# A change to a kernel

A Trainium2 kernel in Tile for eight cores. Each change is traced through the code before it is run; then its result is given, and at the end why.

## The reference

~~~python
import numpy as np
import jax
import jax.numpy as jnp
def _softmax(x, axis=-1):
    return jax.nn.softmax(x, axis=axis)
def _gelu(x):
    return jax.nn.gelu(x, approximate=True)
def _silu(x):
    return jax.nn.silu(x)
def _sigmoid(x):
    return jax.nn.sigmoid(x)
def _layernorm(x, axis=-1, eps=1e-05):
    m = jnp.mean(x, axis=axis, keepdims=True)
    v = jnp.var(x, axis=axis, keepdims=True)
    return (x - m) / jnp.sqrt(v + eps)
def _scatter_add(tgt, idx, src, axis=0):
    return tgt.at[idx].add(src)
def _segment_sum(src, seg, n):
    return jax.ops.segment_sum(src, seg, n)
kernel_name = 'mk_seq_postln_d1_jaxref_r8_642313'
def setup_float32(seed: int=0):
    np.random.seed(seed)
    _w = jnp.asarray
    def _L0_attn_setup():
        import jax, jax.numpy as jnp
        import numpy as np
        D_MODEL = 128
        NUM_HEADS = 16
        HEAD_DIM = D_MODEL // NUM_HEADS
        ALPHA = 1.0
        key = jax.random.key(0)
        ks = jax.random.split(key, 9)
        B, T, D = (2, 256, D_MODEL)
        s = 1.0 / np.sqrt(D)
        inp = {'x': jax.random.normal(ks[0], (B, T, D), dtype=jnp.float32), 'Wq': jax.random.uniform(ks[1], (D, D), jnp.float32, -s, s), 'bq': jax.random.uniform(ks[2], (D,), jnp.float32, -s, s), 'Wk': jax.random.uniform(ks[3], (D, D), jnp.float32, -s, s), 'bk': jax.random.uniform(ks[4], (D,), jnp.float32, -s, s), 'Wv': jax.random.uniform(ks[5], (D, D), jnp.float32, -s, s), 'bv': jax.random.uniform(ks[6], (D,), jnp.float32, -s, s), 'Wo': jax.random.uniform(ks[7], (D, D), jnp.float32, -s, s), 'bo': jax.random.uniform(ks[8], (D,), jnp.float32, -s, s)}
        return inp
    _L0_attn_in = _L0_attn_setup()
    def _L0_ffn_setup():
        import jax, jax.numpy as jnp
        import numpy as np
        D_IN, D_HID = (128, 512)
        def _ternary(key, shape):
            return jax.random.randint(key, shape, -1, 2).astype(jnp.float32)
        def _tlin(x, w, s):
            return jnp.einsum('bsi,oi->bso', x, w) * s
        key = jax.random.key(0)
        ks = jax.random.split(key, 12)
        inv = lambda fan: 1.0 / np.sqrt(fan).astype(np.float32)
        return {'x': jax.random.normal(ks[0], (4, 256, D_IN), dtype=jnp.float32), 'w1_w': _ternary(ks[1], (D_HID, D_IN)), 'w1_s': jax.random.uniform(ks[2], (D_HID,), dtype=jnp.float32) * inv(D_IN), 'w2_w': _ternary(ks[3], (D_HID, D_IN)), 'w2_s': jax.random.uniform(ks[4], (D_HID,), dtype=jnp.float32) * inv(D_IN), 'h1_w': _ternary(ks[5], (D_HID, D_HID)), 'h1_s': jax.random.uniform(ks[6], (D_HID,), dtype=jnp.float32) * inv(D_HID), 'h2_w': _ternary(ks[7], (D_HID, D_HID)), 'h2_s': jax.random.uniform(ks[8], (D_HID,), dtype=jnp.float32) * inv(D_HID), 'w3_w': _ternary(ks[9], (D_IN, D_HID)), 'w3_s': jax.random.uniform(ks[10], (D_IN,), dtype=jnp.float32) * inv(D_HID)}
    _L0_ffn_in = _L0_ffn_setup()
    _d = {'L0_attn_x': _L0_attn_in['x'], 'L0_attn_Wq': _L0_attn_in['Wq'], 'L0_attn_bq': _L0_attn_in['bq'], 'L0_attn_Wk': _L0_attn_in['Wk'], 'L0_attn_bk': _L0_attn_in['bk'], 'L0_attn_Wv': _L0_attn_in['Wv'], 'L0_attn_bv': _L0_attn_in['bv'], 'L0_attn_Wo': _L0_attn_in['Wo'], 'L0_attn_bo': _L0_attn_in['bo'], 'L0_ffn_w1_w': _L0_ffn_in['w1_w'], 'L0_ffn_w1_s': _L0_ffn_in['w1_s'], 'L0_ffn_w2_w': _L0_ffn_in['w2_w'], 'L0_ffn_w2_s': _L0_ffn_in['w2_s'], 'L0_ffn_h1_w': _L0_ffn_in['h1_w'], 'L0_ffn_h1_s': _L0_ffn_in['h1_s'], 'L0_ffn_h2_w': _L0_ffn_in['h2_w'], 'L0_ffn_h2_s': _L0_ffn_in['h2_s'], 'L0_ffn_w3_w': _L0_ffn_in['w3_w'], 'L0_ffn_w3_s': _L0_ffn_in['w3_s']}
    _x0 = _d['L0_attn_x']
    _d['L0_attn_x'] = jax.random.normal(jax.random.fold_in(jax.random.key(0), 1), (32, 256, 128), dtype=_x0.dtype)
    del _x0
    return _d
def reference_float32(L0_attn_x, L0_attn_Wq, L0_attn_bq, L0_attn_Wk, L0_attn_bk, L0_attn_Wv, L0_attn_bv, L0_attn_Wo, L0_attn_bo, L0_ffn_w1_w, L0_ffn_w1_s, L0_ffn_w2_w, L0_ffn_w2_s, L0_ffn_h1_w, L0_ffn_h1_s, L0_ffn_h2_w, L0_ffn_h2_s, L0_ffn_w3_w, L0_ffn_w3_s):
    def _L0_attn_ref(x, Wq, bq, Wk, bk, Wv, bv, Wo, bo):
        import jax, jax.numpy as jnp
        import numpy as np
        D_MODEL = 128
        NUM_HEADS = 16
        HEAD_DIM = D_MODEL // NUM_HEADS
        ALPHA = 1.0
        B, T, D = x.shape
        H, hd = (NUM_HEADS, HEAD_DIM)
        def split_heads(y):
            return y.reshape(B, T, H, hd).transpose(0, 2, 1, 3)
        Q = split_heads(x @ Wq.T + bq)
        K = split_heads(x @ Wk.T + bk)
        V = split_heads(x @ Wv.T + bv)
        scores = jnp.einsum('bhid,bhjd->bhij', Q, K) / jnp.sqrt(jnp.float32(hd))
        t = jnp.arange(T)
        delta = t[:, None] - t[None, :]
        causal_mask = delta < 0
        decay = jnp.where(causal_mask, 0.0, -delta.astype(jnp.float32) ** ALPHA)
        scores = jnp.where(causal_mask, -jnp.inf, scores) + decay
        attn = jax.nn.softmax(scores, axis=-1)
        out = jnp.einsum('bhij,bhjd->bhid', attn, V)
        out = out.transpose(0, 2, 1, 3).reshape(B, T, D)
        return out @ Wo.T + bo
    def _L0_ffn_ref(x, w1_w, w1_s, w2_w, w2_s, h1_w, h1_s, h2_w, h2_s, w3_w, w3_s):
        import jax, jax.numpy as jnp
        import numpy as np
        D_IN, D_HID = (128, 512)
        def _ternary(key, shape):
            return jax.random.randint(key, shape, -1, 2).astype(jnp.float32)
        def _tlin(x, w, s):
            return jnp.einsum('bsi,oi->bso', x, w) * s
        h = jax.nn.silu(_tlin(x, w1_w, w1_s)) * _tlin(x, w2_w, w2_s)
        h = jax.nn.gelu(_tlin(h, h1_w, h1_s), approximate=False)
        h = jax.nn.gelu(_tlin(h, h2_w, h2_s), approximate=False)
        return _tlin(h, w3_w, w3_s)
    x = L0_attn_x
    x = _layernorm(x + _L0_attn_ref(x, L0_attn_Wq, L0_attn_bq, L0_attn_Wk, L0_attn_bk, L0_attn_Wv, L0_attn_bv, L0_attn_Wo, L0_attn_bo), axis=-1)
    x = _layernorm(x + _L0_ffn_ref(x, L0_ffn_w1_w, L0_ffn_w1_s, L0_ffn_w2_w, L0_ffn_w2_s, L0_ffn_h1_w, L0_ffn_h1_s, L0_ffn_h2_w, L0_ffn_h2_s, L0_ffn_w3_w, L0_ffn_w3_s), axis=-1)
    return x
_drawn_inputs = setup_float32
def setup_float32(seed=0):
    import zlib
    import numpy as np
    out = dict(_drawn_inputs(seed))
    spreads = {}
    factors = {'L0_attn_bq': 8.0,
     'L0_attn_bk': 8.0,
     'L0_ffn_w1_w': 8.0,
     'L0_ffn_w1_s': 8.0,
     'L0_ffn_w2_w': 8.0,
     'L0_ffn_w2_s': 8.0,
     'L0_ffn_h1_w': 8.0,
     'L0_ffn_h1_s': 8.0,
     'L0_ffn_h2_w': 8.0,
     'L0_ffn_h2_s': 8.0,
     'L0_ffn_w3_w': 8.0,
     'L0_ffn_w3_s': 8.0}
    for name, (base, spread) in spreads.items():
        noise = np.random.default_rng([zlib.crc32(name.encode()), seed]).standard_normal(out[name].shape)
        drawn = base * np.exp(spread * noise) if base else spread * noise
        out[name] = jnp.asarray(drawn.astype(out[name].dtype))
    for name, factor in factors.items():
        out[name] = (out[name] * factor).astype(out[name].dtype)
    return out
def setup_inputs():
    return {k: jnp.asarray(v).astype(jnp.bfloat16) for k, v in setup_float32(0).items()}
def reference(**inputs):
    out = reference_float32(**{k: v.astype(jnp.float32) for k, v in inputs.items()})
    return jax.tree.map(lambda v: v.astype(jnp.bfloat16), out)
~~~

## The kernel

This version passes the check below. Lines that stand in the diff are not repeated here, as marked.

~~~python
# ... lines 1 to 3 stand in the diff
import concourse.tile as tile
from concourse import mybir
BF = mybir.dt.bfloat16
F32 = mybir.dt.float32
# ... lines 8 to 14 stand in the diff
    ident = np.eye(128, dtype=np.float32)
    cen = ident - 1.0 / 128.0
    place = np.zeros((128, 2, 128), np.float32)
    for g in range(2):
        for r in range(4):
            for c in range(16):
                place[64 * g + 16 * r + c, g, 32 * r + c] = 1.0
    pos = np.arange(256, dtype=np.float32)
    xq = np.zeros((128, 256), np.float32)
    xk = np.zeros((128, 256), np.float32)
    for r in range(4):
        xq[32 * r + 16] = 1.0
        xk[32 * r + 16] = pos
        xq[32 * r + 17] = -pos
        xk[32 * r + 17] = 1.0
    msk = np.zeros((128, 2), np.float32)
# ... lines 31 to 299 stand in the diff
~~~

## The check

Each version is built for the chip and then run in the instruction-level simulator with its race detector on. The run must end, and the outputs must be finite and agree with the reference within bounds. A version can fail by a data race, a semaphore race, a deadlock, NaN or inf, wrong values, a read of memory that it has not written, or a refusal by the build. The simulator fills memory that was never written with NaN and refuses most reads of bytes that still belong to an earlier tile. Tile gives a tile its slot at its first write; tiles of one tag take their slots in the order in which the code first writes them, while other ready work may be reordered; a deadlock over slots is found when the kernel is built.

## Change 1, to the kernel above

~~~diff
--- before.py
+++ after.py
@@ -1,3 +1,4 @@
+import contextlib
 import numpy as np
 import ml_dtypes
 import concourse.bass as bass
@@ -8,7 +9,9 @@
 ACTF = mybir.ActivationFunctionType
 ALU = mybir.AluOpType
 AX = mybir.AxisListType
+ENG = mybir.EngineType
 R8 = [list(range(8))]
+ISQ = float(1.0 / np.sqrt(8.0))
 def input_shard_spec():
     return {}
 def _consts():
@@ -31,269 +34,296 @@
     for r in range(4):
         msk[32 * r:32 * r + 8, 0] = 1.0
         msk[32 * r + 8:32 * r + 16, 1] = 1.0
-    out = np.concatenate([ident, cen, place.reshape(128, 256), xq, xk, msk], axis=1)
+    causal = np.where((np.arange(128) % 64)[:, None] <= np.arange(64)[None, :], 3e38, 0.0)
+    out = np.concatenate([ident, cen, place.reshape(128, 256), msk, xq, xk, causal], axis=1)
     return np.ascontiguousarray(out.astype(ml_dtypes.bfloat16))
 def kernel(tc, ins, outs):
     nc = tc.nc
     out = outs[0]
     cdram = nc.inline_tensor(_consts(), name="kconsts")
-    NC = 128 + 128 + 256 + 256 + 256 + 2
+    CA = 514
+    CB = 576
     pid = nc.sync.partition_id()
-    import contextlib
     with contextlib.ExitStack() as st:
         cp = st.enter_context(tc.sbuf_pool(name="const", bufs=1))
         wp = st.enter_context(tc.sbuf_pool(name="work", bufs=2))
-        ep = st.enter_context(tc.sbuf_pool(name="exp", bufs=4))
-        pb = st.enter_context(tc.psum_pool(name="pbig", bufs=3))
+        ep = st.enter_context(tc.sbuf_pool(name="exp", bufs=6))
+        pb = st.enter_context(tc.psum_pool(name="pbig", bufs=2))
+        pa = st.enter_context(tc.psum_pool(name="pacc", bufs=1))
         ps = st.enter_context(tc.psum_pool(name="psml", bufs=2))
         def big(name):
             return pb.tile([128, 2, 512], F32, name=name, tag="big")
         def sml(shape, dt, name):
             return ps.tile(shape, dt, name=name, tag="sml")
         x = ins["L0_attn_x"]
-        cst = cp.tile([128, NC], BF, name="cst")
-        nc.scalar.dma_start(out=cst[:], in_=cdram[:, :])
-        xs = cp.tile([128, 8, 128], BF, name="xs")
-        nc.sync.dma_start(
-            out=xs[:],
-            in_=x[bass.ds(pid * 4, 4), :, :].rearrange("b (t p) d -> p (b t) d", p=128))
+        xT = cp.tile([128, 1024], BF, name="xT")
+        for hf in range(2):
+            nc.sync.dma_start_transpose(
+                out=xT[:, 512 * hf:512 * hf + 512].rearrange("p (o c) -> p o c", o=1),
+                in_=x[bass.ds(pid * 4 + 2 * hf, 2), :, :].rearrange("b t d -> (b t) d"))
+        ca = cp.tile([128, CA], BF, name="ca")
+        cb = cp.tile([128, CB], BF, name="cb")
         wqkvo = cp.tile([128, 4, 128], BF, name="wqkvo")
-        bias = cp.tile([128, 4], BF, name="bias")
+        nc.scalar.dma_start(out=ca[:], in_=cdram[:, 0:CA])
         for i, n in enumerate(["q", "k", "v", "o"]):
             nc.scalar.dma_start(out=wqkvo[:, i], in_=ins["L0_attn_W" + n][:, :])
+        vec = cp.tile([32, 128], BF, name="vec")
+        nc.gpsimd.memset(vec[:], 0.0)
         for i, n in enumerate(["q", "k", "v", "o"]):
-            nc.gpsimd.dma_start(out=bias[:, i:i + 1], in_=ins["L0_attn_b" + n][:].rearrange("(p o) -> p o", o=1))
-        w12 = cp.tile([128, 2, 4, 128], BF, name="w12")
-        h12 = cp.tile([128, 2, 4, 512], BF, name="h12")
+            nc.gpsimd.dma_start(out=vec[i:i + 1], in_=ins["L0_attn_b" + n][:].rearrange("(o p) -> o p", o=1))
+        nc.gpsimd.dma_start(out=cb[:], in_=cdram[:, CA:CA + CB])
+        nc.gpsimd.dma_start(out=vec[4:5], in_=ins["L0_ffn_w3_s"][:].rearrange("(o p) -> o p", o=1))
+        for i, n in enumerate(["w1", "w2", "h1", "h2"]):
+            nc.gpsimd.dma_start(out=vec[5 + 4 * i:9 + 4 * i], in_=ins[f"L0_ffn_{n}_s"][:].rearrange("(b p) -> b p", p=128))
+        w12T = cp.tile([128, 2, 512], BF, name="w12T")
+        h12T = cp.tile([128, 2, 4, 512], BF, name="h12T")
         w3 = cp.tile([128, 512], BF, name="w3")
-        sc = cp.tile([128, 4, 4], BF, name="sc")
-        s3 = cp.tile([128, 1], BF, name="s3")
         for i in range(2):
-            nc.sync.dma_start(out=w12[:, i], in_=ins[f"L0_ffn_w{i+1}_w"][:, :].rearrange("(b p) i -> p b i", p=128))
+            nc.sync.dma_start_transpose(out=w12T[:, i:i + 1], in_=ins[f"L0_ffn_w{i+1}_w"][:, :])
         for i in range(2):
-            nc.sync.dma_start(out=h12[:, i], in_=ins[f"L0_ffn_h{i+1}_w"][:, :].rearrange("(b p) i -> p b i", p=128))
+            nc.sync.dma_start_transpose(out=h12T[:, i], in_=ins[f"L0_ffn_h{i+1}_w"][:, :])
         nc.sync.dma_start(out=w3[:], in_=ins["L0_ffn_w3_w"][:, :])
-        for i, n in enumerate(["w1", "w2", "h1", "h2"]):
-            nc.gpsimd.dma_start(out=sc[:, i], in_=ins[f"L0_ffn_{n}_s"][:].rearrange("(b p) -> p b", p=128))
-        nc.gpsimd.dma_start(out=s3[:], in_=ins["L0_ffn_w3_s"][:].rearrange("(p o) -> p o", o=1))
-        ident = cst[:, 0:128]
-        cen = cst[:, 128:256]
-        place = cst[:, 256:512].rearrange("p (g c) -> p g c", g=2)
-        xq = cst[:, 512:768]
-        xk = cst[:, 768:1024]
-        msk = cst[:, 1024:1026]
+        ident = ca[:, 0:128]
+        cen = ca[:, 128:256]
+        place = ca[:, 256:512].rearrange("p (g c) -> p g c", g=2)
+        msk = ca[:, 512:514]
+        xq = cb[:, 0:256]
+        xk = cb[:, 256:512]
+        causal = cb[:, 512:576]
+        warm = cp.tile([128, 1], F32, name="warm")
+        nc.vector.memset(warm[:], 0.0)
+        nc.scalar.activation(warm[:], warm[:], ACTF.Exp)
+        VZ = cp.tile([128, 8, 4, 160], BF, name="VZ")
+        nc.vector.memset(VZ[:, 0:4], 0.0)
+        nc.gpsimd.memset(VZ[:, 4:8], 0.0)
+        OZ = cp.tile([128, 160], BF, name="OZ")
+        nc.vector.memset(OZ[:], 0.0)
+        nc.vector.memset(OZ[:].rearrange("p (k c) -> p k c", c=40)[:, :, 0:8], 1.0)
+        mhalf = cp.tile([128, 8], F32, name="mhalf")
+        nc.gpsimd.memset(mhalf[:], -0.5)
+        ZZ = cp.tile([128, 2, 64], BF, name="ZZ")
+        nc.vector.memset(ZZ[:], 0.0)
         wqT = cp.tile([128, 2, 128], BF, name="wqT")
         wkT = cp.tile([128, 2, 128], BF, name="wkT")
         wvT = cp.tile([128, 128], BF, name="wvT")
+        woT = cp.tile([128, 128], BF, name="woT")
         woC = cp.tile([128, 128], BF, name="woC")
-        pw = big("pw")
-        nc.tensor.matmul(pw[:, 0, 0:256], lhsT=wqkvo[:, 0], rhs=place[:], start=True, stop=True)
-        nc.tensor.matmul(pw[:, 0, 256:512], lhsT=wqkvo[:, 1], rhs=place[:], start=True, stop=True)
-        nc.tensor.matmul(pw[:, 1, 0:128], lhsT=wqkvo[:, 2], rhs=ident, start=True, stop=True)
-        nc.tensor.matmul(pw[:, 1, 128:256], lhsT=wqkvo[:, 3], rhs=cen, start=True, stop=True)
-        for g in range(2):
-            nc.tensor.matmul(pw[:, 1, 256 + g:257 + g], lhsT=place[:, g], rhs=bias[:, 0:1], start=True, stop=True)
-            nc.tensor.matmul(pw[:, 1, 258 + g:259 + g], lhsT=place[:, g], rhs=bias[:, 1:2], start=True, stop=True)
-        nc.vector.tensor_copy(wqT[:].rearrange("p g c -> p (g c)"), pw[:, 0, 0:256])
-        nc.vector.tensor_copy(wkT[:].rearrange("p g c -> p (g c)"), pw[:, 0, 256:512])
-        nc.vector.tensor_copy(wvT[:], pw[:, 1, 0:128])
-        nc.vector.tensor_copy(woC[:], pw[:, 1, 128:256])
-        bqk = cp.tile([128, 4], F32, name="bqk")
-        nc.vector.tensor_copy(bqk[:], pw[:, 1, 256:260])
-        ISQ = float(1.0 / np.sqrt(8.0))
+        cols = cp.tile([128, 32], F32, name="cols")
+        colb = cp.tile([128, 4], BF, name="colb")
+        bo = cp.tile([128, 1], F32, name="bo")
+        xTb = cp.tile([128, 1024], BF, name="xTb")
+        cens3 = cp.tile([128, 128], BF, name="cens3")
+        w3C = cp.tile([128, 4, 128], BF, name="w3C")
         mskf = cp.tile([128, 2], F32, name="mskf")
-        nc.vector.tensor_copy(mskf[:], msk)
         bqs = cp.tile([128, 2], F32, name="bqs")
-        nc.vector.tensor_scalar(bqs[:], bqk[:, 0:2], ISQ, None, op0=ALU.mult)
         bks = cp.tile([128, 2, 2], F32, name="bks")
-        for g in range(2):
-            nc.vector.tensor_tensor(bks[:, g], mskf[:], bqk[:, 2 + g:3 + g].to_broadcast([128, 2]), op=ALU.mult)
         QB = cp.tile([128, 2, 256], F32, name="QB")
         KB = cp.tile([128, 2, 2, 256], F32, name="KB")
-        for g in range(2):
-            nc.vector.tensor_scalar(QB[:, g], xq, bqs[:, g:g + 1], None, op0=ALU.add)
-            for v in range(2):
-                nc.vector.tensor_scalar(KB[:, g, v], xk, bks[:, g, v:v + 1], None, op0=ALU.add)
-        xT = cp.tile([128, 8, 128], BF, name="xT")
-        xTb = cp.tile([128, 8, 128], BF, name="xTb")
-        for hh in range(2):
-            px = sml([128, 4, 128], BF, "px")
-            for t in range(4):
-                nc.tensor.transpose(px[:, t], xs[:, 4 * hh + t], ident)
-            nc.vector.tensor_copy(xT[:, 4 * hh:4 * hh + 4], px[:])
-            nc.gpsimd.tensor_scalar(xTb[:, 4 * hh:4 * hh + 4], xT[:, 4 * hh:4 * hh + 4], bias[:, 3:4], None, op0=ALU.add)
-        diag = cp.tile([128, 4, 4, 128], BF, name="diag")
-        for i in range(4):
-            for b in range(4):
-                nc.gpsimd.tensor_scalar(diag[:, i, b], ident, sc[:, i, b:b + 1], None, op0=ALU.mult)
-        cens3 = cp.tile([128, 128], BF, name="cens3")
-        nc.gpsimd.tensor_scalar(cens3[:], cen, s3[:], None, op0=ALU.mult)
-        w12T = cp.tile([128, 2, 4, 128], BF, name="w12T")
-        h12T = cp.tile([128, 2, 4, 4, 128], BF, name="h12T")
-        w3C = cp.tile([128, 4, 128], BF, name="w3C")
-        def prep_w12():
-            p = big("pwf")
-            for i in range(2):
-                for b in range(4):
-                    nc.tensor.matmul(p[:, i, b * 128:(b + 1) * 128], lhsT=w12[:, i, b], rhs=diag[:, i, b], start=True, stop=True)
-            nc.vector.tensor_copy(w12T[:].rearrange("p i b c -> p i (b c)"), p[:])
-        def prep_h(i, half):
-            p = big("pwf")
-            for kk in range(2):
-                k = 2 * half + kk
-                for b in range(4):
-                    nc.tensor.matmul(p[:, kk, b * 128:(b + 1) * 128], lhsT=h12[:, i, b, k * 128:(k + 1) * 128], rhs=diag[:, 2 + i, b], start=True, stop=True)
-            nc.vector.tensor_copy(h12T[:, i, 2 * half:2 * half + 2].rearrange("p k b c -> p k (b c)"), p[:])
-        def prep_w3():
-            p = big("pwf")
-            for k in range(4):
-                nc.tensor.matmul(p[:, 0, k * 128:(k + 1) * 128], lhsT=w3[:, k * 128:(k + 1) * 128], rhs=cens3[:], start=True, stop=True)
-            nc.vector.tensor_copy(w3C[:].rearrange("p k c -> p (k c)"), p[:, 0])
-        V = cp.tile([128, 8, 16, 9], BF, name="V")
-        nc.gpsimd.memset(V[:, :, :, 8:9], 1.0)
-        VM = cp.tile([128, 4, 16, 2, 9], BF, name="VM")
-        nc.gpsimd.memset(VM[:], 0.0)
-        nc.gpsimd.memset(VM[0:64, :, :, 0, 8:9], 1.0)
-        nc.gpsimd.memset(VM[64:128, :, :, 1, 8:9], 1.0)
-        mhalf = cp.tile([128, 8], F32, name="mhalf")
-        nc.gpsimd.memset(mhalf[:], -0.5)
         QT = cp.tile([128, 2, 4, 256], BF, name="QT")
         KT = cp.tile([128, 2, 2, 4, 256], BF, name="KT")
-        attn = cp.tile([128, 8, 128], BF, name="attn")
-        attnT = cp.tile([128, 8, 128], BF, name="attnT")
+        attnT = cp.tile([128, 1024], BF, name="attnT")
         xn = cp.tile([128, 8, 128], BF, name="xn")
-        xnT = cp.tile([128, 8, 128], BF, name="xnT")
-        y = cp.tile([128, 8, 128], BF, name="y")
-        every = cp.tile([128, 8, 8, 128], BF, name="every")
-        def qkv(hf):
-            xh = xT[:, 4 * hf:4 * hf + 4].rearrange("p t c -> p (t c)")
+        xnT = cp.tile([128, 1024], BF, name="xnT")
+        y = cp.tile([128, 2, 512], BF, name="y")
+        every = cp.tile([128, 2, 8, 512], BF, name="every")
+        def prep_attn():
+            p0 = sml([128, 512], F32, "p0")
+            nc.tensor.matmul(p0[:, 0:256], lhsT=wqkvo[:, 0], rhs=place[:], start=True, stop=True)
+            nc.tensor.matmul(p0[:, 256:512], lhsT=wqkvo[:, 1], rhs=place[:], start=True, stop=True)
+            nc.vector.tensor_copy(wqT[:].rearrange("p g c -> p (g c)"), p0[:, 0:256])
+            nc.vector.tensor_copy(wkT[:].rearrange("p g c -> p (g c)"), p0[:, 256:512])
+            p1 = sml([128, 512], F32, "p1")
+            nc.tensor.matmul(p1[:, 0:32], lhsT=vec[:], rhs=ident[0:32, 0:32], start=True, stop=True)
+            nc.vector.tensor_copy(cols[:], p1[:, 0:32])
+            nc.vector.tensor_copy(colb[:], p1[:, 0:4])
             for g in range(2):
-                p = big("pqk")
-                nc.tensor.matmul(p[:, 0], lhsT=wqT[:, g], rhs=xh, start=True, stop=True)
-                nc.tensor.matmul(p[:, 1], lhsT=wkT[:, g], rhs=xh, start=True, stop=True)
-                nc.vector.scalar_tensor_tensor(
-                    QT[:, g, 2 * hf:2 * hf + 2], p[:, 0].rearrange("p (b c) -> p b c", b=2), ISQ,
-                    QB[:, g:g + 1].to_broadcast([128, 2, 256]), op0=ALU.mult, op1=ALU.add)
+                nc.tensor.matmul(p1[:, 32 + g:33 + g], lhsT=place[:, g], rhs=colb[:, 0:1], start=True, stop=True)
+                nc.tensor.matmul(p1[:, 34 + g:35 + g], lhsT=place[:, g], rhs=colb[:, 1:2], start=True, stop=True)
+            nc.vector.tensor_copy(mskf[:], msk)
+            nc.vector.tensor_scalar(bqs[:], p1[:, 32:34], ISQ, None, op0=ALU.mult)
+            for g in range(2):
+                nc.vector.tensor_tensor(bks[:, g], mskf[:], p1[:, 34 + g:35 + g].to_broadcast([128, 2]), op=ALU.mult)
+            for g in range(2):
+                nc.vector.tensor_scalar(QB[:, g], xq, bqs[:, g:g + 1], None, op0=ALU.add)
                 for v in range(2):
-                    nc.vector.scalar_tensor_tensor(
-                        KT[:, g, v, 2 * hf:2 * hf + 2], p[:, 1].rearrange("p (b c) -> p b c", b=2), mskf[:, v:v + 1],
-                        KB[:, g, v:v + 1].to_broadcast([128, 2, 256]), op0=ALU.mult, op1=ALU.add)
+                    nc.vector.tensor_scalar(KB[:, g, v], xk, bks[:, g, v:v + 1], None, op0=ALU.add)
+        def prep_vo():
+            p2 = sml([128, 512], F32, "p2")
+            wop = cp.tile([128, 128], BF, name="wop")
+            nc.gpsimd.tensor_copy(wop[:].rearrange("p (c k d) -> p c k d", k=4, c=4), wqkvo[:, 3].rearrange("p (k c d) -> p c k d", k=4, c=4))
+            nc.tensor.matmul(p2[:, 0:128], lhsT=wqkvo[:, 2], rhs=ident, start=True, stop=True)
+            nc.scalar.activation(wvT[:], p2[:, 0:128], ACTF.Copy)
+            nc.tensor.matmul(p2[:, 128:256], lhsT=wqkvo[:, 3], rhs=ident, start=True, stop=True)
+            nc.tensor.matmul(p2[:, 256:384], lhsT=wop[:], rhs=cen, start=True, stop=True)
+            nc.scalar.activation(woT[:], p2[:, 128:256], ACTF.Copy)
+            nc.scalar.activation(woC[:], p2[:, 256:384], ACTF.Copy)
+        def prep_bo():
+            p3 = sml([128, 512], F32, "p3")
+            nc.tensor.matmul(p3[:, 0:1], lhsT=woT[:], rhs=colb[:, 2:3], start=True, stop=True)
+            nc.vector.tensor_tensor(bo[:], cols[:, 3:4], p3[:, 0:1], op=ALU.add)
+            nc.vector.tensor_scalar(xTb[:], xT[:], bo[:], None, op0=ALU.add)
+        def prep_w3():
+            nc.vector.tensor_scalar(cens3[:], cen, cols[:, 4:5], None, op0=ALU.mult)
+            p = sml([128, 512], F32, "pw3")
+            for k in range(4):
+                nc.tensor.matmul(p[:, k * 128:(k + 1) * 128], lhsT=w3[:, k * 128:(k + 1) * 128], rhs=cens3[:], start=True, stop=True)
+            nc.vector.tensor_copy(w3C[:].rearrange("p k c -> p (k c)"), p[:])
+        def proj_q(hf, g):
+            p = sml([128, 2, 256], F32, "pq")
+            nc.tensor.matmul(p[:], lhsT=wqT[:, g], rhs=xT[:, 512 * hf:512 * hf + 512], start=True, stop=True)
+            nc.vector.scalar_tensor_tensor(QT[:, g, 2 * hf:2 * hf + 2], p[:], ISQ, QB[:, g:g + 1].to_broadcast([128, 2, 256]), op0=ALU.mult, op1=ALU.add)
+        def proj_k(hf, g):
+            p = sml([128, 2, 256], F32, "pk")
+            nc.tensor.matmul(p[:], lhsT=wkT[:, g], rhs=xT[:, 512 * hf:512 * hf + 512], start=True, stop=True)
+            for v in range(2):
+                nc.vector.scalar_tensor_tensor(KT[:, g, v, 2 * hf:2 * hf + 2], p[:], mskf[:, v:v + 1], KB[:, g, v:v + 1].to_broadcast([128, 2, 256]), op0=ALU.mult, op1=ALU.add)
+        def proj_v(hf):
             p = sml([128, 4, 128], F32, "pv")
             for t in range(4):
+                c0 = 512 * hf + 128 * t
                 if t % 2 == 0:
-                    nc.tensor.matmul(p[:, t], lhsT=xT[:, 4 * hf + t], rhs=wvT[:], start=True, stop=True)
+                    nc.tensor.matmul(p[:, t], lhsT=xT[:, c0:c0 + 128], rhs=wvT[:], start=True, stop=True)
                 else:
-                    nc.tensor.matmul(p[0:64, t], lhsT=xT[:, 4 * hf + t, 64:128], rhs=wvT[:], start=True, stop=True)
-                    nc.tensor.matmul(p[64:128, t], lhsT=xT[:, 4 * hf + t, 0:64], rhs=wvT[:], start=True, stop=True)
-            nc.vector.tensor_copy(V[:, 4 * hf:4 * hf + 4, :, 0:8], p[:].rearrange("p t (h d) -> p t h d", h=16))
-            for bb in range(2):
-                b = 2 * hf + bb
-                nc.gpsimd.tensor_copy(VM[0:64, b, :, 0, 0:8], V[0:64, 2 * b, :, 0:8])
-                nc.gpsimd.tensor_copy(VM[64:128, b, :, 1, 0:8], V[64:128, 2 * b + 1, :, 0:8])
-        def attention(b):
-            Es = []
-            for g in range(2):
-                for r in range(4):
-                    s = big("s")
-                    e = ep.tile([128, 2, 320], BF, name="e", tag="e", bufs=10)
+                    nc.tensor.matmul(p[0:64, t], lhsT=xT[:, c0 + 64:c0 + 128], rhs=wvT[:], start=True, stop=True)
+                    nc.tensor.matmul(p[64:128, t], lhsT=xT[:, c0:c0 + 64], rhs=wvT[:], start=True, stop=True)
+            for t in range(4):
+                dst = VZ[:, 4 * hf + t].rearrange("p c (k e) -> p c k e", e=40)[:, :, :, 0:8]
+                src = p[:, t].rearrange("p (k c d) -> p c k d", k=4, c=4)
+                if hf == 0:
+                    nc.scalar.activation(dst, src, ACTF.Copy)
+                else:
+                    nc.vector.tensor_copy(dst, src)
+        Es = {}
+        acc = {}
+        def qk(n):
+            b, k, v = n // 8, (n // 2) % 4, n % 2
+            g, rp = k // 2, k % 2
+            s = big("s")
+            e = ep.tile([128, 2, 5, 64], BF, name="e", tag="e")
+            for (o0, j, c0, i0, w) in ((0, 0, 0, 0, 128), (64, 1, 128, 64, 192), (0, 3, 128, 192, 64), (64, 2, 0, 128, 128), (0, 0, 192, 128, 128)):
+                for bb in range(2):
+                    r = 2 * rp + bb
                     rr = slice(32 * r, 32 * r + 32)
-                    for v in range(2):
-                        k, q = KT[rr, g, v, b], QT[rr, g, b]
-                        for (o0, j, c0, i0, n) in ((0, 3, 0, 192, 64), (0, 0, 64, 0, 256), (64, 2, 0, 192, 64), (64, 2, 64, 128, 64), (64, 1, 128, 64, 192)):
-                            nc.tensor.matmul(s[o0:o0 + 64, v, c0:c0 + n], lhsT=k[:, 64 * j:64 * j + 64], rhs=q[:, i0:i0 + n], start=True, stop=True, tile_position=(32 * r, o0))
-                    nc.scalar.activation(e[:], s[:, :, 0:320], ACTF.Exp)
-                    for o0 in (0, 64):
-                        es = e[o0:o0 + 64, :, o0:o0 + 128].rearrange("p h (k c) -> p h k c", k=2)
-                        nc.gpsimd.affine_select(es, es, pattern=[[0, 2], [0, 2], [1, 64]], compare_op=ALU.is_ge, fill=0.0, base=0, channel_multiplier=-1)
-                    Es.append(e)
-            po = sml([128, 2, 16, 9], F32, "po")
-            for h in range(16):
-                e = Es[h // 2][:, h % 2]
-                v01, v32 = V[:, 2 * b, h], V[:, 2 * b + 1, h]
-                nc.tensor.matmul(po[0:64, :, h], lhsT=e[:, 64:128], rhs=VM[:, b, h], start=True, stop=False, skip_group_check=True)
-                nc.tensor.matmul(po[64:128, 0, h], lhsT=e[:, 128:192], rhs=v01, start=True, stop=True, skip_group_check=True)
-                nc.tensor.matmul(po[64:128, 1, h], lhsT=e[:, 0:64], rhs=v32, start=False, stop=False, skip_group_check=True)
-                nc.tensor.matmul(po[:, 1, h], lhsT=e[:, 192:320], rhs=v01, start=False, stop=True, skip_group_check=True)
-            rc = wp.tile([128, 32, 1], F32, name="rc")
-            pov = po[:].rearrange("p t h d -> p (t h) d")
-            nc.vector.reciprocal(rc[:], pov[:, :, 8:9])
-            nc.vector.tensor_tensor(attn[:, 2 * b:2 * b + 2].rearrange("p t (h d) -> p (t h) d", h=16), pov[:, :, 0:8], rc[:].to_broadcast([128, 32, 8]), op=ALU.mult)
-        S128 = float(np.sqrt(128.0))
+                    nc.tensor.matmul(s[o0:o0 + 64, bb, c0:c0 + w], lhsT=KT[rr, g, v, b, 64 * j:64 * j + 64], rhs=QT[rr, g, b, i0:i0 + w], start=True, stop=True, tile_position=(32 * r, o0))
+            nc.scalar.activation(e[:].rearrange("p h k c -> p h (k c)"), s[:, :, 0:320], ACTF.Exp)
+            em = e[:, :, 0:3:2, :]
+            mb = causal.rearrange("p (a c) -> p a c", a=1).rearrange("p (x a) c -> p x a c", x=1).to_broadcast([128, 2, 2, 64])
+            nc.vector.tensor_tensor(em, em, mb, op=ALU.min)
+            Es[n] = e
+        def av(q):
+            b, k = q // 4, q % 4
+            if k == 0:
+                acc[b] = (pa.tile([128, 2, 256], F32, name="accT", tag="accT"), pa.tile([128, 2, 256], F32, name="accB", tag="accB"))
+            aT, aB = acc[b]
+            if k == 0:
+                for c in range(4):
+                    nc.tensor.matmul(aB[32 * c:32 * c + 32, :, 0:64], lhsT=ZZ[64:128, 0, 0:32], rhs=ZZ[64:128], start=True, stop=True, tile_position=(64, 32 * c), skip_group_check=True)
+            for u in range(2):
+                for (o0, t, c0, i0, w) in ((0, 0, 0, 0, 128), (64, 0, 128, 64, 192), (0, 0, 192, 128, 128), (64, 1, 0, 128, 128), (0, 1, 128, 192, 64)):
+                    dst = aT if o0 == 0 else aB
+                    for c in range(4):
+                        bb, v = c // 2, c % 2
+                        e = Es[2 * q + v][o0:o0 + 64, bb].rearrange("p k c -> p (k c)")
+                        l = VZ[o0:o0 + 64, 2 * b + t, c, 32 * k:32 * k + 32] if u == 0 else OZ[o0:o0 + 64, 32 * k:32 * k + 32]
+                        nc.tensor.matmul(dst[32 * c:32 * c + 32, u, i0:i0 + w], lhsT=l, rhs=e[:, c0:c0 + w], start=(k == 0 and u == 0 and o0 == 0 and i0 == 0), stop=(k == 3), tile_position=(o0, 32 * c), skip_group_check=True)
         def ln(pr, dst, n):
-            sq = wp.tile([128, n, 128], F32, name="sq")
+            sq = wp.tile([128, n, 128], BF, name="sq")
             ss = wp.tile([128, n], F32, name="ss")
             rs = wp.tile([128, n, 1], F32, name="rs")
-            nc.scalar.activation(sq[:], pr, ACTF.Square)
-            nc.vector.tensor_reduce(ss[:], sq[:], axis=AX.X, op=ALU.add)
-            nc.gpsimd.tensor_scalar(ss[:], ss[:], 1.0 / 128.0, 1e-5, op0=ALU.mult, op1=ALU.add)
+            for t in range(n):
+                nc.scalar.activation(sq[:, t], pr[:, t], ACTF.Square, scale=float(1.0 / np.sqrt(128.0)), accum_out=ss[:, t:t + 1])
+            nc.gpsimd.tensor_scalar(ss[:], ss[:], 1e-5, None, op0=ALU.add)
             nc.gpsimd.tensor_tensor(rs[:, :, 0], ss[:], mhalf[:, 0:n], op=ALU.pow)
             nc.vector.tensor_tensor(dst, pr, rs[:].to_broadcast([128, n, 128]), op=ALU.mult)
-        def post_attn(b):
+        def norm(b):
+            aT, aB = acc[b]
+            u = wp.tile([128, 2, 256], F32, name="u")
+            uB = wp.tile([128, 2, 256], F32, name="uB")
+            rc = wp.tile([128, 256], F32, name="rc")
+            nc.vector.tensor_copy(uB[:], aB[:])
+            nc.vector.tensor_tensor(u[:], aT[:], uB[:], op=ALU.add)
+            nc.vector.reciprocal(rc[:], u[:, 1])
+            nc.vector.tensor_tensor(attnT[:, 256 * b:256 * b + 256], u[:, 0], rc[:], op=ALU.mult)
+        def post1(b):
+            pr = sml([128, 2, 128], F32, "pr")
+            for t in range(2):
+                c = slice(256 * b + 128 * t, 256 * b + 128 * t + 128)
+                nc.tensor.matmul(pr[:, t], lhsT=xTb[:, c], rhs=cen, start=True, stop=False)
+                nc.tensor.matmul(pr[:, t], lhsT=attnT[:, c], rhs=woC[:], start=False, stop=True)
+            ln(pr[:], xn[:, 2 * b:2 * b + 2], 2)
+        def post2(b):
             pt = sml([128, 2, 128], BF, "pt")
             for t in range(2):
-                nc.tensor.transpose(pt[:, t], attn[:, 2 * b + t], ident)
-            nc.vector.tensor_scalar(attnT[:, 2 * b:2 * b + 2], pt[:], bias[:, 2:3], None, op0=ALU.add)
-            pr = sml([128, 2, 128], F32, "pr")
-            for t in range(2):
-                nc.tensor.matmul(pr[:, t], lhsT=xTb[:, 2 * b + t], rhs=cen, start=True, stop=False)
-                nc.tensor.matmul(pr[:, t], lhsT=attnT[:, 2 * b + t], rhs=woC[:], start=False, stop=True)
-            ln(pr[:], xn[:, 2 * b:2 * b + 2], 2)
-            pt2 = sml([128, 2, 128], BF, "pt2")
-            for t in range(2):
-                nc.tensor.transpose(pt2[:, t], xn[:, 2 * b + t], ident)
-            nc.vector.tensor_copy(xnT[:, 2 * b:2 * b + 2], pt2[:])
-        def ffn(hf):
-            xh = xnT[:, 4 * hf:4 * hf + 4].rearrange("p t c -> p (t c)")
-            g1 = wp.tile([128, 4, 512], BF, name="g1")
+                nc.tensor.transpose(pt[:, t], xn[:, 2 * b + t], ident)
+            nc.vector.tensor_copy(xnT[:, 256 * b:256 * b + 256], pt[:].rearrange("p t c -> p (t c)"))
+        g1s = [cp.tile([128, 4, 512], BF, name=f"g1_{i}") for i in range(2)]
+        g2s = [cp.tile([128, 4, 512], BF, name=f"g2_{i}") for i in range(2)]
+        g3s = [cp.tile([128, 4, 512], BF, name=f"g3_{i}") for i in range(2)]
+        def ffn1(hf, m):
+            xh = xnT[:, 512 * hf:512 * hf + 512]
+            p = big("pf1")
+            nc.tensor.matmul(p[:, 0], lhsT=w12T[:, 0, 128 * m:128 * m + 128], rhs=xh, start=True, stop=True)
+            nc.tensor.matmul(p[:, 1], lhsT=w12T[:, 1, 128 * m:128 * m + 128], rhs=xh, start=True, stop=True)
+            sl = wp.tile([128, 512], BF, name="sl", bufs=3)
+            nc.scalar.activation(sl[:], p[:, 0], ACTF.Silu, scale=cols[:, 5 + m:6 + m])
+            nc.vector.scalar_tensor_tensor(g1s[hf][:, m], p[:, 1], cols[:, 9 + m:10 + m], sl[:], op0=ALU.mult, op1=ALU.mult)
+        def ffn2(hf, i, m):
+            src, dst = ((g1s, g2s), (g2s, g3s))[i]
+            p = sml([128, 512], F32, "pf2") if m % 2 else big("pf2b")[:, 0]
+            for k in range(4):
+                nc.tensor.matmul(p[:], lhsT=h12T[:, i, k, 128 * m:128 * m + 128], rhs=src[hf][:, k], start=(k == 0), stop=(k == 3))
+            nc.scalar.activation(dst[hf][:, m], p[:], ACTF.Gelu, scale=cols[:, 13 + 4 * i + m:14 + 4 * i + m])
+        def ffn3(hf):
+            pr = sml([128, 4, 128], F32, "pr2")
+            xv = xnT[:, 512 * hf:512 * hf + 512].rearrange("p (c t) -> p t c", t=4)
+            for t in range(4):
+                nc.tensor.matmul(pr[:, t], lhsT=xv[:, t], rhs=cen, start=True, stop=False)
+                for k in range(4):
+                    nc.tensor.matmul(pr[:, t], lhsT=g3s[hf][:, k].rearrange("p (c t) -> p t c", t=4)[:, t], rhs=w3C[:, k], start=False, stop=(k == 3))
+            ln(pr[:], y[:, hf].rearrange("p (t c) -> p t c", t=4), 4)
+        of = out[:, :, :].rearrange("(r h b) (p t) d -> h b p r (t d)", r=8, h=2, t=4)
+        def send(hf):
+            with tc.collective(replica_groups=R8, shared_outs=[every[:, hf]], sems=1) as cc:
+                (recv,) = cc.sems
+                cc.remote_dma_broadcast_einops(every[:, hf], y[:, hf], remote_sem=recv, repeat="R p f -> S p R f")
+                cc.wait_inc(recv, 16, acquire=[every[:, hf]])
+            for b in range(2):
+                eng = nc.sync if b == 0 else nc.scalar
+                eng.dma_start(out=of[hf, b], in_=every[64 * b:64 * b + 64, hf])
+        with tc.manual_schedule(engines={ENG.PE}):
+            prep_attn()
+            proj_q(0, 0)
+            proj_k(0, 0)
+            prep_vo()
+            qk(0)
+            qk(1)
+            proj_v(0)
+            proj_q(0, 1)
+            proj_k(0, 1)
+            fill = {1: [prep_bo], 2: [lambda: proj_q(1, 0)], 3: [lambda: proj_k(1, 0)],
+                    4: [lambda: proj_q(1, 1)], 5: [lambda: proj_k(1, 1), lambda: post1(0)],
+                    6: [lambda: proj_v(1), lambda: post2(0)], 7: [prep_w3],
+                    9: [lambda: post1(1)], 10: [lambda: post2(1)],
+                    13: [lambda: post1(2)], 14: [lambda: post2(2)]}
+            for q in range(16):
+                for n in (2 * q + 2, 2 * q + 3):
+                    if n < 32:
+                        qk(n)
+                av(q)
+                if q % 4 == 3:
+                    norm(q // 4)
+                for f in fill.get(q, []):
+                    f()
             for m in range(4):
-                p = big("pf1")
-                nc.tensor.matmul(p[:, 0], lhsT=w12T[:, 0, m], rhs=xh, start=True, stop=True)
-                nc.tensor.matmul(p[:, 1], lhsT=w12T[:, 1, m], rhs=xh, start=True, stop=True)
-                sl = wp.tile([128, 512], BF, name="sl", bufs=3)
-                nc.scalar.activation(sl[:], p[:, 0], ACTF.Silu)
-                nc.vector.tensor_tensor(g1[:, m], p[:, 1], sl[:], op=ALU.mult)
-            src = g1
-            for i in range(2):
-                dst = wp.tile([128, 4, 512], BF, name=f"gg{i}")
-                for m2 in range(2):
-                    p = big("pf2")
-                    for mm in range(2):
-                        m = 2 * m2 + mm
-                        for k in range(4):
-                            nc.tensor.matmul(p[:, mm], lhsT=h12T[:, i, k, m], rhs=src[:, k], start=(k == 0), stop=(k == 3))
-                    nc.scalar.activation(dst[:, 2 * m2:2 * m2 + 2], p[:], ACTF.Gelu)
-                src = dst
-            for t2 in range(2):
-                pr = sml([128, 2, 128], F32, "pr2")
-                for tt in range(2):
-                    t = 2 * t2 + tt
-                    nc.tensor.matmul(pr[:, tt], lhsT=xnT[:, 4 * hf + t], rhs=cen, start=True, stop=False)
-                    for k in range(4):
-                        nc.tensor.matmul(pr[:, tt], lhsT=src[:, k, t * 128:(t + 1) * 128], rhs=w3C[:, k], start=False, stop=(k == 3))
-                ln(pr[:], y[:, 4 * hf + 2 * t2:4 * hf + 2 * t2 + 2], 2)
-        qkv(0)
-        attention(0)
-        prep_w12()
-        attention(1)
-        post_attn(0)
-        prep_h(0, 0)
-        prep_h(0, 1)
-        qkv(1)
-        attention(2)
-        post_attn(1)
-        prep_h(1, 0)
-        prep_h(1, 1)
-        prep_w3()
-        attention(3)
-        post_attn(2)
-        post_attn(3)
-        ffn(0)
-        ffn(1)
-        with tc.collective(replica_groups=R8, shared_outs=[every[:]], sems=1) as cc:
-            (recv,) = cc.sems
-            cc.remote_dma_broadcast_einops(every[:].rearrange("p r t d -> p r (t d)"), y[:].rearrange("p t d -> p (t d)"), remote_sem=recv, repeat="R p f -> S p R f")
-            cc.wait_inc(recv, 16, acquire=[every[:]])
-        of = out[:, :, :].rearrange("(r b) (t p) d -> r p (b t) d", r=8, p=128)
-        for r in range(8):
-            eng = nc.sync if r % 2 == 0 else nc.scalar
-            eng.dma_start(out=of[r], in_=every[:, r])
+                ffn1(0, m)
+            post1(3)
+            post2(3)
+            for m in range(4):
+                ffn1(1, m)
+            for hf in range(2):
+                for i in range(2):
+                    for m in range(4):
+                        ffn2(hf, i, m)
+                ffn3(hf)
+        for hf in range(2):
+            send(hf)
~~~

### Trace

1. Hunks in order.
- Header: adds `contextlib`, `ENG`, `ISQ`; constants reordered, `causal` [128,64] added.
- Pools: `big` 2 slots × 2 banks, new `pacc` tags `accT`/`accB` × 1 bank, `sml` 2 × 1 bank; `exp` has 6 slots.
- Loads: `dma_start_transpose` for x, w1, w2, h1, h2; bias and scale vectors become rows of `vec` [32,128].
- Prep: `cols`, `colb`, `bo`, `wop`, `VZ`, `OZ`, `ZZ`.
- Attention: `qk`, `av`, `norm`, with head-transposed accumulation.
- LN uses `accum_out`; the w1, h1 and h2 scales move into activations; output tokens are interleaved by 4.
- Two half-size collectives; PE order fixed by `manual_schedule`.

2. Constants. 128+128+256+2 = 514 = `CA`; 256+256+64 = 576 = `CB`. Slices `ca[:, 512:514]`, `cb[:, 0:256]`, `256:512`, `512:576` match the new concatenation order. 3e38 is finite in bf16.

3. PSUM space. big 4 banks + acc 2 + sml 2 = 8, which is exactly the memory. `accT` [128,2,256] F32 is 2048 bytes, one bank.

4. `vec`: rows 0..3 biases, 4 w3_s, then `5 + 4 * i:9 + 4 * i` for i=0..3 gives 5..20. Rows 21..31 come from the memset of all rows, so `p1[:, 0:32]` multiplies no NaN. Column users `5+m`, `9+m`, `13+4*i+m`, `4:5` agree.

5. Weight transposes. w1 [512,128] goes to [128,1,512]; h [512,512] goes to [128,4,512], used as `h12T[:, i, k, 128*m...]`: partition is input feature 128k+p, column is output. The dtype is 2-byte, the queue is SP, the destination is SBUF and row counts are multiples of 16, which are among the conditions the Trainium skill gives. All transposes sit on one stream. The dynamic source with `pid` uses a register of the same engine, sync. How the builder treats a dynamic transpose source is not shown.

6. Heads. `place` puts feature 64g+16r+c at row 32r+c, so head = 8g+2r+v. With k=2g+rp and r=2rp+bb that is 4k+2bb+v = 4k+c for c=2bb+v, as `av` assumes. `VZ` puts head 4k+c at offset 40k; window 32k..32k+31 holds it at 8k: k=0→0, k=1→40−32=8, k=3→120−96=24. No other head falls in a window. Output row is 32c+8k+d. `wop` permutes Wo's inputs (k c d)→(c k d), so `woC` rows match.

7. Is every column of `s` written before Exp reads 0:320? Low half: 0:128, 128:192, 192:320. High half: 128:320, 0:128. Complete. Diagonal blocks: low block 0 is key 0/query 0, low block 2 is key 3/query 192; high block 0 is key 2/query 128, high block 2 is key 1/query 64. `e[:, :, 0:3:2, :]` selects exactly blocks 0 and 2. Masked scores carry at most about +63 plus a small dot product, so exp stays finite, and min with 0 clears it.

8. Do row tiles share a bank in `qk`? Bank is `bb`, row tile is 32·(2rp+bb); each bank sees one row tile. The slot's next user waits for the Exp that reads it. In `av`, row tile 0 goes only to `aT` and row tile 64 only to `aB`; this closes the row-tile collision the Trainium skill warns of.

9. Written bits in `av`, b=0, k=0. For each c, the first `aT` matmul has `start` true (u=0, o0=0, i0=0) on quadrant c: bits of the whole bank in that quadrant clear, columns 0:128 are written. (i0=128,w=128) finds clear bits and overwrites; (192,64) adds. For u=1 bits are clear: 0:128 and 128:256 overwrite, 192:256 adds. k=1..3 add everywhere.
For `aB`, the `ZZ` matmul with start clears the quadrant and writes zeros at 0:64 for both u; (64..256) overwrites, (128..256) adds. So `norm` reads no unwritten column. Neither case has a second start that wipes a partial sum.

10. V blocks. Even t holds blocks 0/1; odd t holds 3 low, 2 high. `av` uses (0,t0) block 0, (64,t0) block 1, (64,t1) block 2, (0,t1) block 3, with e columns as in step 7. `OZ` replicates denominators over eight rows, so `u[:, 1]` is positive everywhere.

11. Slots. Trip q first issues `qk(2q+2)`, `qk(2q+3)`, then `av(q)`; at most four live `e` of 6. At q=4 the new `accT` waits for `norm(0)`, which ran on DVE after q=3 and needs no later PE work. Last trip q=15 has no `qk`. `sml` users each drain through ACT or DVE without a later third sml tile: `post1` ends in `ln`, `post2` in a copy. No cycle appears.

12. Order of producers. `proj_q(1,0)`/`proj_k(1,0)` come at q=2,3; b=2 begins at n=16, issued at q=7. `proj_v(1)` at q=6 precedes av(8). `prep_bo` at q=1 precedes `post1(0)` at q=5, after `norm(0)`. `post2(1)` at q=10 precedes `ffn1(0,·)`.

13. Operand rules. `norm` copies `aB` to SBUF first, so its add has one PSUM input; `bks` and `prep_bo` likewise. GpSimd touches only SBUF in `ln`, `wop` and memsets. 64-row by 32-column tiles start at 0/64 and 32c, agreeing with operand partitions. Matmul outputs with 3-D shape against a flat 512 rhs match in count; the preceding version already wrote a flat output from 3-D `place[:]`.

14. Arithmetic. Wo·bv moved to `bo` is right since weights sum to one. `(x/√128)²` summed is the mean square, plus 1e-5, pow −0.5. `w1_s` as Silu scale, `w2_s` in the STT, and h scales inside Gelu all match the reference; `cens3` keeps w3_s.

15. Output. `xv` takes token 4c+t of a half; c=64b+p gives batch b, token 4p+t. `of[hf,b]` is [64,8,512] with batch 4r+2h+b; `every[64*b:64*b+64, hf]` has the same shape. Agreed.

16. Could the two collectives mix? Each declares its own `sems=1`, disjoint `every[:, hf]`, and waits 16 with `acquire` before the output DMA, as the single one did. The internals of a repeated collective are not visible; the printed lines show no shared bytes.

17. Weighing: no fault followed from the lines. The riskiest new access is the `norm` read of `aB`, closed by the `ZZ` matmul filling columns 0:64 and by separate `accT`/`accB` banks. Remaining doubt lies in the dynamic transpose load and the second collective. The forecast is that the version will pass.

Verdict before the run: it passes the check (chance of passing: 75 in 100).

### Result

The version passed the check.

## Why change 1 passed

A near version produced NaN or inf:

~~~text
concourse.bass_interp.WorkerFailure: Worker process crashed during simulation: 1 (exit code 1), 2 (exit code 1), 3 (exit code 1), 4 (exit code 1), 5 (exit code 1), 6 (exit code 1), 7 (exit code 1), 8 (exit code 1)
Worker 1 raised bass_rust.NonfiniteError: rc_561 has 2048 nonfinite elements, 6.25%
(The other workers' errors are in this exception's `raised`, and on stderr.)
~~~

From that version to this one:

~~~diff
--- before.py
+++ after.py
@@ -226,5 +226,5 @@
                         e = Es[2 * q + v][o0:o0 + 64, bb].rearrange("p k c -> p (k c)")
                         l = VZ[o0:o0 + 64, 2 * b + t, c, 32 * k:32 * k + 32] if u == 0 else OZ[o0:o0 + 64, 32 * k:32 * k + 32]
-                        nc.tensor.matmul(dst[32 * c:32 * c + 32, u, i0:i0 + w], lhsT=l, rhs=e[:, c0:c0 + w], start=(k == 0 and t == 0), stop=(k == 3), tile_position=(o0, 32 * c), skip_group_check=True)
+                        nc.tensor.matmul(dst[32 * c:32 * c + 32, u, i0:i0 + w], lhsT=l, rhs=e[:, c0:c0 + w], start=(k == 0 and u == 0 and o0 == 0 and i0 == 0), stop=(k == 3), tile_position=(o0, 32 * c), skip_group_check=True)
         def ln(pr, dst, n):
             sq = wp.tile([128, n, 128], BF, name="sq")
~~~

The easiest place to break is the shared bank `accT`. It holds numerators (`u` = 0) and denominators (`u` = 1) of four `k` steps, and a start clears the written bits of the whole bank in its quadrant. That rule is the Trainium skill's PSUM page.

The printed `start=(k == 0 and u == 0 and o0 == 0 and i0 == 0)` fires once per quadrant of `aT`, first. All later columns find clear bits and overwrite, or set bits and add. `aB` gets its only start from the `ZZ` matmul, which also zeroes columns 0:64.

The near version's `start=(k == 0 and t == 0)` fires again at `i0` = 128 and for `u` = 1. After its last start on `aT`, only columns 128:256 of `u` = 1 have set bits. At `k` = 1 columns 0:128 are therefore overwritten, and the `k` = 0 rows get the zeros of the `OZ` window. In columns 64:128 `aB` still adds a denominator; in 0:64 it holds zero.

So `reciprocal(rc[:], u[:, 1])` meets zero in 4 × 8 rows × 64 columns = 2048 of 128 × 256 = 32768 elements, 6.25%, exactly the message for `rc_561`.

The trace in hindsight. The forecast was right. Step 9 decided it: one start per quadrant in `aT`, the `ZZ` start in `aB`, and no second start to wipe a partial sum. Step 17 named the `aB` read as riskiest; the near run shows the start flag of `aT` to be at least as delicate, which step 9 had closed. Steps 5 and 16 left the dynamic transpose source and the second collective open; the pass settles both for the checker only, and a chip is not run.

To carry over. When a change packs several accumulating column ranges into one PSUM bank, list every start in issue order per quadrant and mark which columns still have their bits set when the next accumulation step arrives.
